# Attention scores and row maxima issued one unit ahead, across step boundaries, with the slot order on the tensor and vector engines rearranged

A Trainium2 kernel in raw Bass, reviewed for correctness before it was run.

## The reference

~~~python
import numpy as np
import jax
import jax.numpy as jnp
def _softmax(x, axis=-1):
    return jax.nn.softmax(x, axis=axis)
def _gelu(x):
    return jax.nn.gelu(x, approximate=True)
def _silu(x):
    return jax.nn.silu(x)
def _sigmoid(x):
    return jax.nn.sigmoid(x)
def _layernorm(x, axis=-1, eps=1e-05):
    m = jnp.mean(x, axis=axis, keepdims=True)
    v = jnp.var(x, axis=axis, keepdims=True)
    return (x - m) / jnp.sqrt(v + eps)
def _scatter_add(tgt, idx, src, axis=0):
    return tgt.at[idx].add(src)
def _segment_sum(src, seg, n):
    return jax.ops.segment_sum(src, seg, n)
kernel_name = 'mk_lm_tower_d1_tok_ids1024_r4_5a1593'
def setup_inputs(seed: int=0):
    np.random.seed(seed)
    _w = jnp.asarray
    def _rec_inputs():
        import jax
        import jax.numpy as jnp
        _rk = jax.random.key(seed)
        x = jax.random.randint(jax.random.fold_in(_rk, 1), (32, 128), 0, 50226, jnp.int32)
        return x
    x = _rec_inputs()
    def _L0_tok_setup():
        import jax, jax.numpy as jnp
        import numpy as np
        B, T, D, H, L, V = (8, 256, 256, 16, 4, 50257)
        HD = D // H
        DF = 4 * D
        EPS = 1e-05
        def _layernorm(x, w, b):
            m = jnp.mean(x, axis=-1, keepdims=True)
            v = jnp.mean((x - m) ** 2, axis=-1, keepdims=True)
            return (x - m) * jax.lax.rsqrt(v + EPS) * w + b
        key = jax.random.key(seed)
        ks = jax.random.split(key, 17)
        s = 0.02
        n = lambda k, shape: (jax.random.normal(k, shape) * s).astype(jnp.float32)
        return {'idx': jax.random.randint(ks[0], (B, T), 0, V), 'tok_emb': n(ks[1], (V, D)), 'pos_emb': n(ks[2], (T, D)), 'wq': n(ks[3], (L, D, D)), 'wk': n(ks[4], (L, D, D)), 'wv': n(ks[5], (L, D, D)), 'w_proj': n(ks[6], (L, D, D)), 'b_proj': jnp.zeros((L, D), jnp.float32), 'ln1_w': jnp.ones((L, D), jnp.float32), 'ln1_b': jnp.zeros((L, D), jnp.float32), 'ln2_w': jnp.ones((L, D), jnp.float32), 'ln2_b': jnp.zeros((L, D), jnp.float32), 'w1': n(ks[7], (L, D, DF)), 'b1': jnp.zeros((L, DF), jnp.float32), 'w2': n(ks[8], (L, DF, D)), 'b2': jnp.zeros((L, D), jnp.float32)}
    _L0_tok_all = _L0_tok_setup()
    _L0_tok_in = {k: v for k, v in _L0_tok_all.items() if k in ('tok_emb', 'pos_emb', 'wq', 'wk', 'wv', 'w_proj', 'b_proj', 'ln1_w', 'ln1_b', 'ln2_w', 'ln2_b', 'w1', 'b1', 'w2', 'b2')}
    del _L0_tok_all
    def _L0_attn_setup():
        import jax, jax.numpy as jnp
        import numpy as np
        D_MODEL = 256
        N_HEADS = 16
        def get_freqs(seq, n_dim):
            inv = 1.0 / 10000.0 ** (jnp.arange(0, n_dim, 2, dtype=jnp.float32) / n_dim)
            pos = jnp.arange(seq, dtype=jnp.float32)
            return pos[:, None] * inv[None, :]
        def rope(x, freq):
            xf = x.astype(jnp.float32)
            x1 = xf[..., 0::2]
            x2 = xf[..., 1::2]
            cos = jnp.cos(freq)[None, :, None, :]
            sin = jnp.sin(freq)[None, :, None, :]
            r1 = x1 * cos - x2 * sin
            r2 = x1 * sin + x2 * cos
            out = jnp.stack([r1, r2], axis=-1).reshape(x.shape)
            return out.astype(x.dtype)
        key = jax.random.key(seed)
        k1, k2, k3, k4, k5 = jax.random.split(key, 5)
        batch, seq = (2, 512)
        x = jax.random.normal(k1, (batch, seq, D_MODEL), dtype=jnp.float16)
        scale = jnp.float16(0.02)
        qw = jax.random.normal(k2, (D_MODEL, D_MODEL), dtype=jnp.float16) * scale
        kw = jax.random.normal(k3, (D_MODEL, D_MODEL), dtype=jnp.float16) * scale
        vw = jax.random.normal(k4, (D_MODEL, D_MODEL), dtype=jnp.float16) * scale
        ow = jax.random.normal(k5, (D_MODEL, D_MODEL), dtype=jnp.float16) * scale
        return {'x': x, 'qw': qw, 'kw': kw, 'vw': vw, 'ow': ow}
    _L0_attn_all = _L0_attn_setup()
    _L0_attn_in = {k: v for k, v in _L0_attn_all.items() if k in ('qw', 'kw', 'vw', 'ow')}
    del _L0_attn_all
    def _L0_ffn_setup():
        import jax, jax.numpy as jnp
        import numpy as np
        S, B, D, E, C, FF = (512, 4, 256, 8, 512, 1024)
        N = S * B
        key = jax.random.key(seed)
        ks = jax.random.split(key, 7)
        return {'hidden_states': jax.random.normal(ks[0], (S, B, D), dtype=jnp.float32), 'combine_weights': jax.random.uniform(ks[1], (N, E), dtype=jnp.float32), 'top_idx': jax.random.randint(ks[2], (C, E), 0, N, dtype=jnp.int64), 'W1': jax.random.normal(ks[3], (E, D, FF), dtype=jnp.float32) * (1.0 / np.sqrt(D)), 'b1': jnp.zeros((E, FF), dtype=jnp.float32), 'W2': jax.random.normal(ks[4], (E, FF, D), dtype=jnp.float32) * (1.0 / np.sqrt(FF)), 'b2': jnp.zeros((E, D), dtype=jnp.float32)}
    _L0_ffn_all = _L0_ffn_setup()
    _L0_ffn_in = {k: v for k, v in _L0_ffn_all.items() if k in ('combine_weights', 'top_idx', 'W1', 'b1', 'W2', 'b2')}
    del _L0_ffn_all
    return {'x': x, 'L0_tok_tok_emb': _L0_tok_in['tok_emb'], 'L0_tok_pos_emb': _L0_tok_in['pos_emb'], 'L0_tok_wq': _L0_tok_in['wq'], 'L0_tok_wk': _L0_tok_in['wk'], 'L0_tok_wv': _L0_tok_in['wv'], 'L0_tok_w_proj': _L0_tok_in['w_proj'], 'L0_tok_b_proj': _L0_tok_in['b_proj'], 'L0_tok_ln1_w': _L0_tok_in['ln1_w'], 'L0_tok_ln1_b': _L0_tok_in['ln1_b'], 'L0_tok_ln2_w': _L0_tok_in['ln2_w'], 'L0_tok_ln2_b': _L0_tok_in['ln2_b'], 'L0_tok_w1': _L0_tok_in['w1'], 'L0_tok_b1': _L0_tok_in['b1'], 'L0_tok_w2': _L0_tok_in['w2'], 'L0_tok_b2': _L0_tok_in['b2'], 'L0_attn_qw': _L0_attn_in['qw'], 'L0_attn_kw': _L0_attn_in['kw'], 'L0_attn_vw': _L0_attn_in['vw'], 'L0_attn_ow': _L0_attn_in['ow'], 'L0_ffn_combine_weights': _L0_ffn_in['combine_weights'], 'L0_ffn_top_idx': _L0_ffn_in['top_idx'], 'L0_ffn_W1': _L0_ffn_in['W1'], 'L0_ffn_b1': _L0_ffn_in['b1'], 'L0_ffn_W2': _L0_ffn_in['W2'], 'L0_ffn_b2': _L0_ffn_in['b2']}
def reference(x, L0_tok_tok_emb, L0_tok_pos_emb, L0_tok_wq, L0_tok_wk, L0_tok_wv, L0_tok_w_proj, L0_tok_b_proj, L0_tok_ln1_w, L0_tok_ln1_b, L0_tok_ln2_w, L0_tok_ln2_b, L0_tok_w1, L0_tok_b1, L0_tok_w2, L0_tok_b2, L0_attn_qw, L0_attn_kw, L0_attn_vw, L0_attn_ow, L0_ffn_combine_weights, L0_ffn_top_idx, L0_ffn_W1, L0_ffn_b1, L0_ffn_W2, L0_ffn_b2):
    import jax
    import jax.numpy as jnp
    def _L0_tok_ref(idx, tok_emb, pos_emb, wq, wk, wv, w_proj, b_proj, ln1_w, ln1_b, ln2_w, ln2_b, w1, b1, w2, b2):
        import jax, jax.numpy as jnp
        import numpy as np
        B, T, D, H, L, V = (8, 256, 256, 16, 4, 50257)
        HD = D // H
        DF = 4 * D
        EPS = 1e-05
        def _layernorm(x, w, b):
            m = jnp.mean(x, axis=-1, keepdims=True)
            v = jnp.mean((x - m) ** 2, axis=-1, keepdims=True)
            return (x - m) * jax.lax.rsqrt(v + EPS) * w + b
        b, t = idx.shape
        x = tok_emb[idx] + pos_emb[:t]
        causal_mask = jnp.tril(jnp.ones((t, t), dtype=bool))
        scale = jnp.asarray(D, x.dtype) ** (-0.5)
        for l in range(L):
            h = _layernorm(x, ln1_w[l], ln1_b[l])
            q = (h @ wq[l]).reshape(b, t, H, HD)
            k = (h @ wk[l]).reshape(b, t, H, HD)
            v = (h @ wv[l]).reshape(b, t, H, HD)
            scores = jnp.einsum('bthd,bshd->bhts', q, k) * scale
            scores = jnp.where(causal_mask, scores, -jnp.inf)
            attn = jax.nn.softmax(scores, axis=-1)
            ctx = jnp.einsum('bhts,bshd->bthd', attn, v).reshape(b, t, D)
            x = x + (ctx @ w_proj[l] + b_proj[l])
            h2 = _layernorm(x, ln2_w[l], ln2_b[l])
            ff = jax.nn.relu(h2 @ w1[l] + b1[l]) @ w2[l] + b2[l]
            x = x + ff
        return x
    def _L0_attn_ref(x, qw, kw, vw, ow):
        import jax, jax.numpy as jnp
        import numpy as np
        D_MODEL = 256
        N_HEADS = 16
        def get_freqs(seq, n_dim):
            inv = 1.0 / 10000.0 ** (jnp.arange(0, n_dim, 2, dtype=jnp.float32) / n_dim)
            pos = jnp.arange(seq, dtype=jnp.float32)
            return pos[:, None] * inv[None, :]
        def rope(x, freq):
            xf = x.astype(jnp.float32)
            x1 = xf[..., 0::2]
            x2 = xf[..., 1::2]
            cos = jnp.cos(freq)[None, :, None, :]
            sin = jnp.sin(freq)[None, :, None, :]
            r1 = x1 * cos - x2 * sin
            r2 = x1 * sin + x2 * cos
            out = jnp.stack([r1, r2], axis=-1).reshape(x.shape)
            return out.astype(x.dtype)
        batch, seq, dim = x.shape
        n_heads = N_HEADS
        n_dim = dim // n_heads
        Q = (x @ qw).reshape(batch, seq, n_heads, n_dim)
        K = (x @ kw).reshape(batch, seq, n_heads, n_dim)
        V = (x @ vw).reshape(batch, seq, n_heads, n_dim)
        freq = get_freqs(seq, n_dim)
        Q = rope(Q, freq)
        K = rope(K, freq)
        Q = jnp.transpose(Q, (0, 2, 1, 3))
        K = jnp.transpose(K, (0, 2, 1, 3))
        V = jnp.transpose(V, (0, 2, 1, 3))
        score = Q @ jnp.swapaxes(K, -1, -2) / jnp.sqrt(jnp.float16(dim))
        score = score.astype(jnp.float32)
        mask = jnp.tril(jnp.ones((1, 1, seq, seq), dtype=jnp.float32))
        score = score - 10000000000.0 * (1.0 - mask)
        weights = jax.nn.softmax(score, axis=-1)
        attn = weights @ V.astype(jnp.float32)
        merged = jnp.transpose(attn, (0, 2, 1, 3)).reshape(batch, seq, dim)
        out = merged @ ow.astype(jnp.float32)
        return out
    def _L0_ffn_ref(hidden_states, combine_weights, top_idx, W1, b1, W2, b2):
        import jax, jax.numpy as jnp
        import numpy as np
        S, B, D, E, C, FF = (512, 4, 256, 8, 512, 1024)
        N = S * B
        s, b, d = hidden_states.shape
        x = hidden_states.reshape(-1, d)
        tok = top_idx.T
        gathered = x[tok]
        h = jax.nn.gelu(jnp.einsum('ecd,edf->ecf', gathered, W1) + b1[:, None, :])
        out_e = jnp.einsum('ecf,efd->ecd', h, W2) + b2[:, None, :]
        e_ids = jnp.arange(tok.shape[0])[:, None]
        w = combine_weights[tok, e_ids]
        weighted = (out_e * w[..., None]).reshape(-1, d)
        out = jnp.zeros_like(x).at[tok.reshape(-1)].add(weighted)
        return out.reshape(s, b, d)
    h = _L0_tok_ref(x, L0_tok_tok_emb, L0_tok_pos_emb, L0_tok_wq, L0_tok_wk, L0_tok_wv, L0_tok_w_proj, L0_tok_b_proj, L0_tok_ln1_w, L0_tok_ln1_b, L0_tok_ln2_w, L0_tok_ln2_b, L0_tok_w1, L0_tok_b1, L0_tok_w2, L0_tok_b2)
    h = h + _L0_attn_ref(_layernorm(h, axis=-1), L0_attn_qw, L0_attn_kw, L0_attn_vw, L0_attn_ow)
    h = h + _L0_ffn_ref(_layernorm(h, axis=-1), L0_ffn_combine_weights, L0_ffn_top_idx, L0_ffn_W1, L0_ffn_b1, L0_ffn_W2, L0_ffn_b2)
    return h
_drawn_inputs = setup_inputs
def setup_inputs(seed=0):
    import zlib
    import numpy as np
    out = dict(_drawn_inputs(seed))
    spreads = {'L0_tok_b_proj': (0.0, 0.1),
     'L0_tok_ln1_w': (1.0, 0.2),
     'L0_tok_ln1_b': (0.0, 0.1),
     'L0_tok_ln2_w': (1.0, 0.2),
     'L0_tok_ln2_b': (0.0, 0.1),
     'L0_tok_b1': (0.0, 0.1),
     'L0_tok_b2': (0.0, 0.1),
     'L0_ffn_b1': (0.0, 0.1),
     'L0_ffn_b2': (0.0, 0.1)}
    factors = {'L0_tok_wq': 8.0, 'L0_tok_wk': 8.0, 'L0_attn_qw': 29.187, 'L0_attn_kw': 27.552}
    for name, (base, spread) in spreads.items():
        noise = np.random.default_rng([zlib.crc32(name.encode()), seed]).standard_normal(out[name].shape)
        drawn = base * np.exp(spread * noise) if base else spread * noise
        out[name] = jnp.asarray(drawn.astype(out[name].dtype))
    for name, factor in factors.items():
        out[name] = (out[name] * factor).astype(out[name].dtype)
    return out
~~~

## The kernel before

This version passed the check below.

Parts that the change does not touch are left out, as marked.

~~~python
from contextlib import ExitStack
import concourse.bass as bass
from concourse import mybir
F32 = mybir.dt.float32
F16 = mybir.dt.float16
BF16 = mybir.dt.bfloat16
I32 = mybir.dt.int32
U32 = mybir.dt.uint32
ALU = mybir.AluOpType
ACT = mybir.ActivationFunctionType
AX_X = mybir.AxisListType.X
P = 128
NB, T = 32, 128
D = 256
KD = D // P
H, HD = 16, 16
PAIRS = H // 2
L = 4
FF = 4 * D
KF = FF // P
GB = 4
NG = NB // GB
N5 = GB * T
TOWER = L * NG
INST = TOWER + NG
UNITS = GB * H // 4
SLOTS = UNITS
HV = 2 * HD + 1
E, CAP = 8, 512
MB = 16
NCH = E * CAP // P
HOT = 256
EPS = 1e-5
WS = 16.0
LOADS = 12 * 16
SPLITS = 6
SCORE = 1.0 / (WS * WS * 16.0)
A_TOWER = [("t", 0, 2), ("t", 1, 3), ("q", 0, 4), ("q", 1, 5), ("k", 0, 6), ("k", 1, 7), ("v", 0, 8), ("v", 1, 9)]
A_ROTARY = [("t", 0, 2), ("t", 1, 3), ("q", 0, 4), ("qs", 0, 5), ("q", 1, 6), ("qs", 1, 7),
            ("k", 0, 8), ("ks", 0, 9), ("k", 1, 10), ("ks", 1, 11), ("v", 0, 12), ("v", 1, 13)]
C_TOWER = [("ct", 0, 1), ("ct", 1, 2), ("pj", 0, 3), ("pj", 1, 4), ("t", 0, 6), ("t", 1, 7)] + \
          [("f1", j, 8 + j // 2) for j in range(KF)] + [("f2", 0, 12), ("f2", 1, 14)]
C_ROTARY = C_TOWER[:4]
LN_C_SLOT = 4
def tower_model_kernel(nc, ids, tok_emb, pos_emb, wq, wk, wv, w_proj, b_proj, ln1_w, ln1_b, ln2_w, ln2_b,
# ... lines 46 to 48 left out
    def sb(name, shape, dt):
        return ctx.enter_context(nc.sbuf_tensor(name, shape, dt))
    def psum(name, shape):
        return ctx.enter_context(nc.psum_tensor(name, shape, F32))
    def sem(name):
        return ctx.enter_context(nc.semaphore(name))
# ... lines 55 to 128 left out
    stack_d = nc.dram_tensor("stack_d", (2, 2, P, 2, 2, N5), F16).ap()
    tokens_d = nc.dram_tensor("tokens_d", (MB * T, D), F32).ap()
# ... lines 131 to 174 left out
    def hc(n, rotary):
        return n * 2 + 10 * TOWER if rotary else n * 12
    def wait(eng, s, value):
        if not isinstance(value, int) or value > 0:
            eng.wait_ge(s, value)
# ... lines 180 to 206 left out
    def a_uses(A, slot):
        return uses({"t": A_TOWER, "r": A_ROTARY, None: []}[A], slot)
    def c_uses(C, slot):
        return uses({"t": C_TOWER, "r": C_ROTARY, None: []}[C], slot)
    def group(g):
# ... lines 212 to 214 left out
    PASSES = ((0, 0), (1, 0), (0, 1))
    E_USES = [("t", 0), ("t", 1)] + [("f1", j) for j in range(KF)] + [("f2", 0), ("f2", 1)]
    U_E, H_E = uc(INST, True), hc(INST, True)
# ... lines 218 to 227 left out
    def _(sp):
# ... lines 229 to 244 left out
        load_layer(0)
        def step(n, par, ga, gc, la, lc, A, B, C, prep):
            for which in range(2):
                if A is None:
                    continue
                if A == "t":
                    sp.wait_ge(a_free, ua(n, False) + 4 + 2 * which)
                    sp.nop(nofuse=True)
                else:
                    sp.wait_ge(r_lo, (n - TOWER) * 4 + 2 + 2 * which)
                    sp.nop(nofuse=True)
                wait(sp, st_q, n * 128)
                sp.nop(nofuse=True)
                wait(sp, st_k, n * 256)
                sp.nop(nofuse=True)
                sp.dma_start(stack_d[par, which], qk_hl[:, which]).then_inc(st_out, 16)
                sp.wait_ge(st_out, n * 32 + 16 * (which + 1))
                sp.nop(nofuse=True)
                wait(sp, st_ready, (n - 1) * UNITS)
                sp.nop(nofuse=True)
                for c in range(4):
                    for j in range(2):
                        if which == 0:
                            rows = stack_d[par, 0, :, j, c // 2, :].rearrange("(i p) n -> p i n", p=32)
                            sp.dma_start(qs[32 * c:32 * c + 32, par, 4 * j:4 * j + 4, :], rows).then_inc(st_q, 16)
                        else:
                            for e in range(2):
                                r = 32 * c + HD * e
                                rows = stack_d[par, 1, :, j, c % 2, :].rearrange("(i e p) n -> e p i n", e=2, p=HD)[e]
                                sp.dma_start(ks[r:r + HD, par, 4 * j:4 * j + 4, e, :], rows).then_inc(st_k, 16)
            if prep == "c":
                sp.wait_ge(s_w1, la + 1)
# ... lines 277 to 299 left out
        for g in range(MB // GB, NG):
            sp.dma_start(out[g * GB:(g + 1) * GB].rearrange("b t d -> t b d"), group(g)).then_inc(s_out, 16)
        def expert(e, par, k):
            one = bass.ds(e, 1)
            sp.wait_ge(m_l1, e)
# ... lines 305 to 310 left out
            sp.nop(nofuse=True)
            sp.dma_start(e_row[par][:], e_b2[one, :].broadcast_to([P, D])).then_inc(m_row[par], 16)
        sp.wait_ge(c_free, U_E)
        sp.nop(nofuse=True)
# ... lines 315 to 334 left out
    def _(pool):
# ... lines 336 to 340 left out
        nc.gpsimd.memset(vs[:], 1.0).then_inc(s_zero, 1)
        nc.gpsimd.memset(ks[:], 0.0).then_inc(s_zero, 1)
        pool.wait_ge(s_zero, 3)
        def inv_std(mv, ve, rs, s_mv, s_ve, s_rs, n):
# ... lines 345 to 349 left out
        def add_contexts(b, q):
            pool.wait_ge(o_free, b * 8 + q + 1)
            dst = cx[:, q // 2, P * (q % 2):P * (q % 2) + P].rearrange("p (h d) -> p h d", d=HD)
            nc.gpsimd.tensor_tensor(dst, o_hl[:, :, 0, :], o_hl[:, :, 1, :], ALU.add).then_inc(o_ctx, 1)
        def add_row(row, g, done):
            pool.nop(nofuse=True)
            nc.gpsimd.tensor_tensor(group(g), group(g), row[:, :].unsqueeze(1).broadcast_to([P, GB, D]), ALU.add).then_inc(done, 1)
        def step(n, par, ga, gc, la, lc, A, B, C, prep):
            b, c = n - 1, n - 2
            for s in range(SLOTS):
# ... lines 360 to 363 left out
                for k, kind, j in a_uses(A, s):
                    if kind in ("qs", "ks"):
                        r = (n - TOWER) * 4 + 2 * (kind == "ks") + j
                        pool.wait_ge(a_free, ua(n, True) + k + 1)
                        wait(pool, r_lo, r)
                        nc.gpsimd.tensor_tensor(rot, rot_a, rot_b, ALU.add).then_inc(r_sum, 1)
                if B:
                    pool.wait_ge(p_exp, b * UNITS + s + 1)
                    wait(pool, pv, b * UNITS + s - 3)
                    flat = pr[:, s % 4].rearrange("p h t -> p (h t)")
                    nc.gpsimd.tensor_tensor(pr_lo[:, s % 4].rearrange("p h t -> p (h t)"), flat, hi_view(flat),
# ... lines 375 to 382 left out
                if C == "t" and s == LN_C_SLOT:
                    inv_std(c_mv, c_ve, c_rs, c_mvs, c_ves, c_rstd, c)
                if C == "t" and s == LN_C_SLOT + 2:
                    pool.wait_ge(c_xn, c * GB + GB)
                    add_row(row2, gc, s_row2)
# ... lines 388 to 404 left out
    def _(act):
        def step(n, par, ga, gc, la, lc, A, B, C, prep):
            b, c = n - 1, n - 2
            for s in range(SLOTS):
                for k, kind, j in a_uses(A, s):
                    if kind in ("t", "v") or A == "t":
                        act.wait_ge(a_ready, ua(n, A == "r") + k + 1)
                    if kind == "t":
                        nc.scalar.activation(a_xt[:, j, 0, :], ps_a[:, :], ACT.Copy).then_inc(a_hi, 1)
                    elif kind == "v":
                        if j == 0:
                            wait(act, pv, (n - 1) * UNITS)
                        src = ps_a[:, :].rearrange("p (b h d) -> p b h d", b=2, h=H)
                        nc.scalar.activation(vs[:, par, 2 * j:2 * j + 2, :, 0:HD], src, ACT.Copy,
                                             scale=1.0 if A == "t" else WS).then_inc(a_hi, 1)
                    elif A == "t":
                        w = int(kind == "k")
                        wait(act, st_out, n * 32)
                        if kind == "q" and j == 0:
                            act.wait_ge(s_bias_a, la * 2 + 2)
                        nc.scalar.activation(qk_hl[:, w, j, 0, :], ps_a[:, :], ACT.Identity,
                                             bias=bqk[:, 2 * w + j:2 * w + j + 1]).then_inc(a_hi, 1)
                if B:
                    act.wait_ge(st_ready, b * UNITS + s + 1)
                    wait(act, pv, b * UNITS + s - 3)
                    nc.scalar.activation(pr[:, s % 4], ps_st[s % 2][:], ACT.Exp, scale=SCORE).then_inc(p_exp, 1)
                for k, kind, j in a_uses(A, s):
                    if kind in ("qs", "ks"):
                        w = int(kind == "ks")
                        r = (n - TOWER) * 4 + 2 * w + j
                        act.wait_ge(r_sum, r + 1)
                        act.wait_ge(st_out, n * 32)
                        nc.scalar.activation(qk_hl[:, w, j, 0, :], rot, ACT.Copy).then_inc(r_hi, 1)
                for k, kind, j in c_uses(C, s):
                    if kind in ("pj", "f2"):
                        continue
                    act.wait_ge(c_ready, uc(c, C == "r") + k + 1)
                    bank = ps_c[k % 2]
                    if kind == "ct":
                        nc.scalar.activation(cxt[:, j, 0, :], bank[:, :], ACT.Copy).then_inc(c_hi, 1)
                    elif kind == "t":
                        nc.scalar.activation(c_xt[:, j, 0, :], bank[:, :], ACT.Copy).then_inc(c_hi, 1)
                    else:
                        if j == 0:
                            act.wait_ge(s_bias_c, lc * 3 + 3)
                        nc.scalar.activation(hid[:, 0, j, :], bank[:, :], ACT.Relu, bias=b1c[:, j:j + 1]).then_inc(c_hi, 1)
        walk(act, step)
        act.wait_ge(m_b1, 16)
        def expert(e, par, k_):
            for k, (kind, j) in enumerate(E_USES):
                if kind == "f2":
                    continue
                act.wait_ge(c_ready, ue(e) + k + 1)
                if kind == "t":
                    nc.scalar.activation(c_xt[:, j, 0, :], ps_c[k % 2][:, :], ACT.Copy).then_inc(c_hi, 1)
                else:
                    act.wait_ge(c_free, ue(e) + k - 1)
                    nc.scalar.activation(act32[:, j % 2, :], ps_c[k % 2][:, :], ACT.Gelu_apprx_tanh,
                                         scale=1.0 / WS, bias=e_b1c[:, bass.ds(e, 1), j:j + 1].rearrange("p a b -> p (a b)")).then_inc(c_hi, 1)
        experts(act, expert)
    @block.tensor
    def _(pe):
        mm = nc.tensor.matmul
        def step(n, par, ga, gc, la, lc, A, B, C, prep):
            b, c, pb = n - 1, n - 2, 1 - par
            UA, UC = ua(n, A == "r"), uc(c, C == "r")
            def tok(bb):
                return slice(T * bb, T * bb + T)
            def scores(u):
                bb, quad = u // 4, u % 4
                dst = ps_s[u % 2]
                wait(pe, mx, b * UNITS + u - 1)
                mm(dst[:], ident16[:], mask_ts[:, :].unsqueeze(1).broadcast_to([P, 4, T]), start=True, stop=False)
                for i in range(2):
                    p = 2 * quad + i
                    last = mm(dst[:, 2 * i:2 * i + 2, :], qs[:, pb, p, tok(bb)], ks[:, pb, p, :, tok(bb)], start=False, stop=i == 1)
                last.then_inc(s_ready, 1)
            def scores_t(u):
                bb, quad = u // 4, u % 4
                dst = ps_st[u % 2]
                pe.wait_ge(mx, b * UNITS + u + 1)
                wait(pe, p_exp, b * UNITS + u - 1)
                mm(dst[:], ident16[:], mask_st[:, :].unsqueeze(1).broadcast_to([P, 4, T]), start=True, stop=False)
                for h in range(4):
                    p = 2 * quad + h // 2
                    mm(dst[:, h, :], negm[:, u % 4, h:h + 1].broadcast_to([P, T]), ident16[:], start=False, stop=False)
                    last = mm(dst[:, h, :], ks[:, pb, p, h % 2, tok(bb)], qs[:, pb, p, tok(bb)], start=False, stop=h == 3)
                last.then_inc(st_ready, 1)
            def times_v(i, pi, u):
                bb, quad = u // 4, u % 4
                pe.wait_ge(p_lo, i * UNITS + u + 1)
                if u % 2 == 0:
                    wait(pe, o_free, i * 8 + u // 2)
                for h in range(4):
                    dst = o_ps[:, 4 * (u % 2) + h, :]
                    v = vs[:, pi, bb, 4 * quad + h, :]
                    mm(dst, hi_view(pr[:, u % 4, h, :]), v, start=True, stop=False)
                    last = mm(dst, pr_lo[:, u % 4, h, :], v, start=False, stop=True)
                last.then_inc(pv, 1)
            def a_use(k, kind, j):
                wait(pe, a_free, UA + k)
                if kind == "t":
                    if j == 0:
                        pe.wait_ge(a_xn, n * GB + GB)
                        if prep == "a":
                            pe.wait_ge(s_bias_a, la * 2 + 2)
                    for bb in range(GB):
                        last = nc.tensor.transpose(ps_a[:, tok(bb)], a_x[:, bb, P * j:P * j + P], ident)
                elif kind == "v":
                    for i in range(2):
                        t = tok(2 * j + i)
                        terms = [(kt, hw, hx) for kt in range(KD) for hw, hx in (PASSES if A == "t" else ((0, 0), (0, 1)))]
                        for z, (kt, hw, hx) in enumerate(terms):
                            w = wa[:, 2, hw, kt, :] if A == "t" else fw[:, 2, kt, :]
                            last = mm(ps_a[:, D * i:D * i + D], a_xt[:, kt, hx, t], w, start=z == 0, stop=z == len(terms) - 1)
                else:
                    if kind == "q" and j == 0:
                        pe.wait_ge(s_wa, la + 1) if A == "t" else pe.wait_ge(s_fws, 4)
                    terms = [(kt, hw, hx) for kt in range(KD) for hw, hx in (PASSES if A == "t" else ((0, 0), (0, 1)))]
                    m = {"q": 0, "k": 1, "qs": 4, "ks": 5}[kind]
                    for z, (kt, hw, hx) in enumerate(terms):
                        w = (wa[:, m, hw, kt, :] if A == "t" else fw[:, m, kt, :])[:, P * j:P * j + P]
                        last = mm(ps_a[:, :], w, a_xt[:, kt, hx, :], start=z == 0, stop=z == len(terms) - 1)
                last.then_inc(a_ready, 1)
            def c_use(k, kind, j):
                bank = ps_c[k % 2]
                if kind != "f2":
                    wait(pe, c_free, UC + max(k - 1, 0))
                if kind == "ct":
                    if j == 0:
                        pe.wait_ge(o_ctx, c * 8 + 8)
                    for bb in range(GB):
                        last = nc.tensor.transpose(bank[:, tok(bb)], cx[:, bb, P * j:P * j + P], ident)
                elif kind == "pj":
                    if j == 0:
                        pe.wait_ge(c_free, UC + 2)
                        if C == "t":
                            pe.wait_ge(s_wp, lc + 1)
                    for i in range(2):
                        t = tok(2 * j + i)
                        terms = [(kt, hw, hx) for kt in range(KD) for hw, hx in (PASSES if C == "t" else ((0, 0), (0, 1)))]
                        for z, (kt, hw, hx) in enumerate(terms):
                            w = wp[:, hw, kt, :] if C == "t" else fw[:, 3, kt, :]
                            last = mm(bank[:, D * i:D * i + D], cxt[:, kt, hx, t], w, start=z == 0, stop=z == len(terms) - 1)
                elif kind == "t":
                    if j == 0:
                        pe.wait_ge(c_xn, c * GB + GB)
                    for bb in range(GB):
                        last = nc.tensor.transpose(bank[:, tok(bb)], c_x[:, bb, P * j:P * j + P], ident)
                elif kind == "f1":
                    if j == 0:
                        pe.wait_ge(c_free, UC + 6)
                        pe.wait_ge(s_w1, lc + 1)
                    last = feed_1(bank, w1s, j)
                last.then_inc(c_ready, 1)
            if prep == "a":
                bias_products_a(n, la)
            for s in range(SLOTS):
                if B:
                    if s == 0:
                        pe.wait_ge(st_q, b * 128 + 128)
                        pe.wait_ge(st_k, b * 256 + 256)
                    scores(s)
                for use in a_uses(A, s):
                    a_use(*use)
                if B:
                    scores_t(s)
                for use in c_uses(C, s):
                    if use[1] != "f2":
                        c_use(*use)
                if C == "t" and s >= 12:
                    j, i = (s - 12) // 2, s % 2
                    k = 14 + j
                    if s == 12:
                        pe.wait_ge(c_lo, c * KF + KF)
                        pe.wait_ge(s_w2, lc + 1)
                    if i == 0:
                        pe.wait_ge(c_free, UC + k - 1)
                    last = feed_2(ps_c[k % 2], w2s, 2 * j + i, i)
                    if i == 1:
                        last.then_inc(c_ready, 1)
                if s == 0 and C:
                    times_v(c, par, UNITS - 1)
                elif s and B:
                    times_v(b, pb, s - 1)
            if prep == "c":
                bias_products_c(n, la)
        def feed_1(bank, w, j):
            terms = [(kt, hw, hx) for kt in range(KD) for hw, hx in PASSES]
            for z, (kt, hw, hx) in enumerate(terms):
                last = mm(bank[:, :], w[:, hw, kt, P * j:P * j + P], c_xt[:, kt, hx, :], start=z == 0, stop=z == len(terms) - 1)
            return last
        def feed_2(bank, w, bb, i):
            terms = [(kt, hw, hx) for kt in range(KF) for hw, hx in PASSES]
            for z, (kt, hw, hx) in enumerate(terms):
                last = mm(bank[:, D * i:D * i + D], hid[:, hx, kt, T * bb:T * bb + T], w[:, hw, kt, :],
                          start=z == 0, stop=z == len(terms) - 1)
            return last
        def bias_products_a(n, l):
            pe.wait_ge(s_ld, l * LOADS + LOADS)
            wait(pe, a_free, ua(n, False))
            for m in range(3):
                for j in range(KD):
                    for kt in range(KD):
                        col = 2 * m + j
                        last = mm(ps_a[:, col:col + 1], raw_a[:, m, kt, P * j:P * j + P], raw_v[:, 1, kt:kt + 1],
                                  start=kt == 0, stop=kt == KD - 1)
            last.then_inc(s_bias_pe, 1)
        def bias_products_c(n, l):
            pe.wait_ge(a_free, ua(n, False) + len(A_TOWER))
            for kt in range(KD):
                mm(ps_a[:, 0:D], bv[:, kt:kt + 1].broadcast_to([P, P]), raw_p[:, kt, :], start=kt == 0, stop=kt == KD - 1)
            for j in range(KF):
                for kt in range(KD):
                    last = mm(ps_a[:, D + j:D + j + 1], raw_1[:, kt, P * j:P * j + P], raw_v[:, 3, kt:kt + 1],
                              start=kt == 0, stop=kt == KD - 1)
            last.then_inc(s_bias_pe, 1)
# ... lines 622 to 624 left out
        walk(pe, step)
        def expert(e, par, k_):
            for k, (kind, j) in enumerate(E_USES):
                bank = ps_c[k % 2]
                pe.wait_ge(c_free, ue(e) + k - 1)
                if kind == "t":
                    if j == 0:
                        pe.wait_ge(m_x[par], k_ * 64 + 64)
                    for ch in range(CAP // P):
                        last = nc.tensor.transpose(bank[:, T * ch:T * ch + T], e_x[par][:, ch, P * j:P * j + P], ident)
                elif kind == "f1":
                    if j == 0:
                        pe.wait_ge(c_free, ue(e) + 2)
                        pe.wait_ge(m_l1, e + 1)
                    last = feed_1(bank, e_w1s[par], j)
                else:
                    if j == 0:
                        pe.wait_ge(c_free, ue(e) + 2 + KF)
                        pe.wait_ge(m_l2, e + 1)
                    for i in range(2):
                        last = feed_2(bank, e_w2s[par], 2 * j + i, i)
                last.then_inc(c_ready, 1)
        experts(pe, expert)
        pe.wait_ge(m_w, E * 4)
        pe.wait_ge(c_free, ue(E))
        for b in range(MB):
# ... lines 651 to 654 left out
            for ch in range(NCH):
                for hl in range(2):
                    last = mm(ps_c[b % 2][:, 0:D], hot[b * T // HOT % 2][:, ch, n0:n0 + T], wout[:, ch, hl, :],
                              start=ch + hl == 0, stop=ch + hl == NCH)
            last.then_inc(c_ready, 1)
    @block.vector
    def _(dve):
        V = nc.vector
        ln_a = (a_st, a_mv, a_rs, a_x, a_stat, a_mvs, a_rstd, a_xn)
        ln_c = (c_st, c_mv, c_rs, c_x, c_stat, c_mvs, c_rstd, c_xn)
        def stats(ln, n, g):
# ... lines 666 to 669 left out
            for i in range(GB):
                dve.wait_ge(s_st, n * GB + i + 1)
                dve.nop(nofuse=True)
                V.bn_aggr(mv[:, i, :], st[:, i, :]).then_inc(s_mv, 1)
        def normalise(ln, n, g, dst=None):
            st, mv, rs, xn, s_st, s_mv, s_rs, s_xn = ln
            dve.wait_ge(s_rs, n + 1)
            for i in range(GB):
                V.tensor_scalar((dst or xn)[:, i, :], x[:, bass.ds(g * GB + i, 1), :].rearrange("p a d -> p (a d)"),
                                mv[:, i, 0:1], rs[:, i:i + 1], ALU.subtract, ALU.mult).then_inc(s_xn, 1)
        def split_lo(dst, raw, scale, hi):
            return V.scalar_tensor_tensor(out=dst, in0=raw, scalar=scale, in1=hi, op0=ALU.mult, op1=ALU.subtract)
        def prep_a(n, l):
            dve.wait_ge(s_ld, l * LOADS + LOADS)
            wait(dve, a_ready, ua(n, False))
            V.tensor_scalar(lnw16[:], raw_v[:, 0:4:2, :], WS, None, ALU.mult).then_inc(s_ln16, 1)
            dve.wait_ge(s_ln16, l + 1)
# ... lines 687 to 695 left out
        def prep_p(c, l):
            wait(dve, c_ready, uc(c, False) + 4)
            V.tensor_scalar(wp[:, 0], raw_p[:], WS, None, ALU.mult).then_inc(s_wh, 1)
            dve.wait_ge(s_wh, l * SPLITS + 3)
            split_lo(wp[:, 1], raw_p[:], WS, wp[:, 0]).then_inc(s_wp, 1)
        def prep_1(c, l):
            wait(dve, c_ready, uc(c, False) + 14)
            for kt in range(KD):
                V.tensor_scalar(w1s[:, 0, kt, :], raw_1[:, kt, :], lnw16[:, 1, kt:kt + 1], None, ALU.mult).then_inc(s_wh, 1)
# ... lines 705 to 708 left out
        def prep_2(n, c, l):
            wait(dve, c_ready, uc(c, False) + 16)
            dve.wait_ge(s_bias_pe, l * 2 + 2)
            wait(dve, s_row1, c + 1)
            wait(dve, s_row2, c + 1)
            wait(dve, c_hi, hc(c, False) + 12)
            V.tensor_tensor(row1[:], ps_a[:, 0:D], raw_rows[:, 0, :], ALU.add).then_inc(s_bias_c, 1)
            V.tensor_copy(row2[:], raw_rows[:, 1, :]).then_inc(s_bias_c, 1)
            V.tensor_tensor(b1c[:], ps_a[:, D:D + KF], raw_b1[:], ALU.add).then_inc(s_b1, 1)
            dve.wait_ge(s_b1, l + 1)
            V.tensor_scalar(b1c[:], b1c[:], WS, None, ALU.mult).then_inc(s_bias_c, 1)
            dve.wait_ge(s_ld2, l * 16 + 16)
            V.tensor_scalar(w2s[:, 0], raw_2, WS, None, ALU.mult).then_inc(s_wh, 1)
            dve.wait_ge(s_wh, l * SPLITS + 6)
            split_lo(w2s[:, 1], raw_2, WS, w2s[:, 0]).then_inc(s_w2, 1)
        def prep_r():
            dve.wait_ge(s_fw, 64)
            for m in range(2):
                src = fw[:, m].rearrange("p k (n two) -> p k n two", two=2)
                dst = fw[:, 4 + m].rearrange("p k (n two) -> p k n two", two=2)
                V.tensor_scalar(dst[:, :, :, 0], src[:, :, :, 1], -1.0, None, ALU.mult).then_inc(s_fws, 1)
                V.tensor_copy(dst[:, :, :, 1], src[:, :, :, 0]).then_inc(s_fws, 1)
        def step(n, par, ga, gc, la, lc, A, B, C, prep):
            b, c = n - 1, n - 2
            UA, UC = ua(n, A == "r"), uc(c, C == "r")
            def contexts(i, q):
                dve.wait_ge(pv, i * UNITS + 2 * q + 2)
                V.reciprocal(rec[:], o_ps[:, :, 2 * HD]).then_inc(o_rec, 1)
                dve.wait_ge(o_rec, i * 8 + q + 1)
                wait(dve, o_ctx, i * 8 + q)
                V.tensor_tensor(o_hl[:].rearrange("p h a d -> p h (a d)"), o_ps[:, :, 0:2 * HD],
                                rec[:, :].unsqueeze(2).broadcast_to([P, 8, 2 * HD]), ALU.mult).then_inc(o_free, 1)
            def rotary_lo(kind, j):
                w = int(kind == "ks")
                r = (n - TOWER) * 4 + 2 * w + j
                dve.wait_ge(r_hi, r + 1)
                V.tensor_tensor(qk_hl[:, w, j, 1, :], rot, qk_hl[:, w, j, 0, :], ALU.subtract).then_inc(r_lo, 1)
            for s in range(SLOTS):
                if s == 0 and A:
                    if isinstance(n, int) and n < 2:
                        position(n)
                    stats(ln_a, n, ga)
                if B:
                    dve.wait_ge(s_ready, b * UNITS + s + 1)
                    V.tensor_reduce(negm[:, s % 4, :], ps_s[s % 2][:], AX_X, ALU.max, negate=True).then_inc(mx, 1)
                if s == 0 and C:
                    contexts(c, 7)
                if s == 0 and A:
                    wait(dve, a_ready, UA)
                    normalise(ln_a, n, ga)
                if s == 1 and prep == "a":
                    prep_a(n, la)
                if s == 1 and prep == "r":
                    prep_r()
                for k, kind, j in a_uses(A, s - 1):
                    if kind in ("qs", "ks"):
                        rotary_lo(kind, j)
                for k, kind, j in a_uses(A, s):
                    if kind in ("t", "v") or A == "t":
                        dve.wait_ge(a_hi, ha(n, A == "r") + (k + 1 if A == "t" or kind == "t" else k - 7))
                    if kind == "t":
                        V.tensor_tensor(a_xt[:, j, 1, :], ps_a[:, :], a_xt[:, j, 0, :], ALU.subtract).then_inc(a_free, 1)
                    elif kind == "v":
                        src = ps_a[:, :].rearrange("p (h d) -> p h d", d=HD)
                        v = vs[:, par, 2 * j:2 * j + 2, :, :].rearrange("p b h v -> p (b h) v")
                        V.scalar_tensor_tensor(out=v[:, :, HD:2 * HD], in0=src, scalar=1.0 if A == "t" else WS,
                                               in1=v[:, :, 0:HD], op0=ALU.mult, op1=ALU.subtract).then_inc(a_free, 1)
                    elif A == "t":
                        w = int(kind == "k")
                        V.scalar_tensor_tensor(out=qk_hl[:, w, j, 1, :], in0=ps_a[:, :], scalar=bqk[:, 2 * w + j:2 * w + j + 1],
                                               in1=qk_hl[:, w, j, 0, :], op0=ALU.add, op1=ALU.subtract).then_inc(a_free, 1)
                    else:
                        r = (n - TOWER) * 4 + 2 * (kind[0] == "k") + j
                        dve.wait_ge(a_ready, UA + k + 1)
                        wait(dve, r_sum, r)
                        table = sin16 if kind[1:] else cos16
                        V.tensor_tensor((rot_b if kind[1:] else rot_a).rearrange("p (b t) -> p b t", t=T),
                                        ps_a[:, :].rearrange("p (b t) -> p b t", t=T),
                                        table.unsqueeze(1).broadcast_to([P, GB, T]), ALU.mult).then_inc(a_free, 1)
                if B and s >= 2 and s % 2 == 0:
                    contexts(b, s // 2 - 1)
                for k, kind, j in c_uses(C, s):
                    if kind == "f2":
                        continue
                    bank = ps_c[k % 2]
                    if kind == "pj":
                        dve.wait_ge(c_ready, UC + k + 1)
                        if C == "t":
                            dve.wait_ge(s_row1, c + 1)
                        residual(bank, gc, j, WS * WS if C == "t" else WS)
                        continue
                    order = k + 1 if k < 2 else k - 1
                    dve.wait_ge(c_hi, hc(c, C == "r") + order)
                    if kind == "ct":
                        V.tensor_tensor(cxt[:, j, 1, :], bank[:, :], cxt[:, j, 0, :], ALU.subtract).then_inc(c_free, 1)
                    elif kind == "t":
                        V.tensor_tensor(c_xt[:, j, 1, :], bank[:, :], c_xt[:, j, 0, :], ALU.subtract).then_inc(c_free, 1)
                    else:
                        V.tensor_scalar(act32[:, j % 2, :], bank[:, :], b1c[:, j:j + 1], 0.0, ALU.add, ALU.max).then_inc(c_free, 1)
                        dve.wait_ge(c_free, UC + k + 1)
                        V.tensor_tensor(hid[:, 1, j, :], act32[:, j % 2, :], hid[:, 0, j, :], ALU.subtract).then_inc(c_lo, 1)
                if C == "t" and s == LN_C_SLOT:
                    dve.wait_ge(c_free, UC + 4)
                    stats(ln_c, c, gc)
                if C == "t" and s == LN_C_SLOT + 1:
                    normalise(ln_c, c, gc)
                if C == "t" and s in (13, 15):
                    j = (s - 13) // 2
                    dve.wait_ge(c_ready, UC + 14 + j + 1)
                    dve.wait_ge(s_row2, c + 1)
                    residual(ps_c[j], gc, j, WS * WS)
                if prep == "c" and s == 8:
                    prep_p(c, la)
                if prep == "c" and s == 13:
                    prep_1(c, la)
            if prep == "c":
                prep_2(n, c, la)
        def residual(bank, g, j, scale):
            dst = x[:, bass.ds(g * GB + 2 * j, 2), :]
            V.scalar_tensor_tensor(out=dst, in0=bank[:, :].rearrange("p (b d) -> p b d", b=2), scalar=1.0 / scale, in1=dst,
                                   op0=ALU.mult, op1=ALU.add).then_inc(c_free, 1)
        def position(g):
            dve.wait_ge(s_emb[g], GB * 16)
            V.tensor_tensor(group(g), group(g), pos[:, :].unsqueeze(1).broadcast_to([P, GB, D]), ALU.add).then_inc(s_pos, 1)
# ... lines 833 to 851 left out
        dve.wait_ge(m_cw, NCH * 16)
        def expert(e, par, k_):
            dve.wait_ge(m_ld1, e * 16 + 16)
            V.tensor_scalar(e_w1s[par][:, 0], raw_1, WS, None, ALU.mult).then_inc(m_h1, 1)
            dve.wait_ge(m_h1, e + 1)
            split_lo(e_w1s[par][:, 1], raw_1, WS, e_w1s[par][:, 0]).then_inc(m_l1, 1)
            dve.wait_ge(m_ld2, e * 16 + 16)
            V.tensor_scalar(e_w2s[par][:, 0], e_raw2, WS, None, ALU.mult).then_inc(m_h2, 1)
            dve.wait_ge(m_h2, e + 1)
            split_lo(e_w2s[par][:, 1], e_raw2, WS, e_w2s[par][:, 0]).then_inc(m_l2, 1)
            for k, (kind, j) in enumerate(E_USES):
                bank = ps_c[k % 2]
                if kind == "t":
                    dve.wait_ge(c_hi, he(e) + k + 1)
                    V.tensor_tensor(c_xt[:, j, 1, :], bank[:, :], c_xt[:, j, 0, :], ALU.subtract).then_inc(c_free, 1)
                elif kind == "f1":
                    dve.wait_ge(c_hi, he(e) + k + 1)
                    V.tensor_copy(hid[:, 0, j, :], act32[:, j % 2, :]).then_inc(m_gh, 1)
                    dve.wait_ge(m_gh, e * KF + j + 1)
                    V.tensor_tensor(hid[:, 1, j, :], act32[:, j % 2, :], hid[:, 0, j, :], ALU.subtract).then_inc(c_free, 1)
                else:
                    dve.wait_ge(c_ready, ue(e) + k + 1)
                    if j == 0:
                        dve.wait_ge(m_row[par], k_ * 16 + 16)
                    for i in range(2):
                        done = V.scalar_tensor_tensor(out=e_tmp[:, 2 * j + i, :], in0=bank[:, D * i:D * i + D], scalar=1.0 / WS,
                                                      in1=e_row[par][:], op0=ALU.mult, op1=ALU.add)
                        done.then_inc(m_o if i == 0 else c_free, 1)
                    for i in range(2):
# ... lines 881 to 885 left out
                        w = e_cw[:, bass.ds(ch, 1), bass.ds(e, 1)].rearrange("p a b -> p (a b)")
                        dst = wout[:, bass.ds(ch, 1), :, :].rearrange("p c h n -> p (c h) n")
                        V.tensor_scalar(dst[:, 0, :], e_tmp[:, 2 * j + i, :], w, None, ALU.mult).then_inc(m_wh, 1)
                        dve.wait_ge(m_wh, e * 4 + 2 * j + i + 1)
                        split_lo(dst[:, 1, :], e_tmp[:, 2 * j + i, :], w, dst[:, 0, :]).then_inc(m_w, 1)
        experts(dve, expert)
        dve.wait_ge(m_idxf, 1)
# ... lines 893 to 908 left out
_INS = ['x', 'L0_tok_tok_emb', 'L0_tok_pos_emb', 'L0_tok_wq', 'L0_tok_wk', 'L0_tok_wv', 'L0_tok_w_proj', 'L0_tok_b_proj',
# ... lines 910 to 926 left out
def kernel(**inputs):
# ... lines 928 to 933 left out
    for name in _INS + ["consts"]:
        a = _constants() if name == "consts" else _np.ascontiguousarray(inputs[name])
        arrays[f"in_{name}_dram"] = a
        args.append(nc.dram_tensor(f"in_{name}_dram", a.shape, _mybir.dt.from_np(a.dtype), kind="ExternalInput").ap())
    args.append(nc.dram_tensor("out_0_dram", (NB, T, D), _mybir.dt.from_np(_np.dtype("float32")), kind="ExternalOutput").ap())
# ... lines 939 to 942 left out
~~~

## The change

The change takes the round trip between score matmuls and row maxima out of each slot. In slot s the tensor engine now issues `scores(b, pb, s + 1)`, and in slot 15 it issues unit 0 of the group that stage A has just produced, so `scores_t(s)` finds its maxima ready. The vector engine follows with `maxima` one unit ahead. `times_v` and `contexts` move earlier in their slots, and the two feed-forward evacuations of a slot free both banks before the low halves are computed.

~~~diff
--- before.py
+++ after.py
@@ -469,16 +469,19 @@
             b, c, pb = n - 1, n - 2, 1 - par
             UA, UC = ua(n, A == "r"), uc(c, C == "r")
             def tok(bb):
                 return slice(T * bb, T * bb + T)
-            def scores(u):
+            def scores(i, pi, u):
                 bb, quad = u // 4, u % 4
                 dst = ps_s[u % 2]
-                wait(pe, mx, b * UNITS + u - 1)
+                if u == 0:
+                    pe.wait_ge(st_q, i * 128 + 128)
+                    pe.wait_ge(st_k, i * 256 + 256)
+                wait(pe, mx, i * UNITS + u - 1)
                 mm(dst[:], ident16[:], mask_ts[:, :].unsqueeze(1).broadcast_to([P, 4, T]), start=True, stop=False)
-                for i in range(2):
-                    p = 2 * quad + i
-                    last = mm(dst[:, 2 * i:2 * i + 2, :], qs[:, pb, p, tok(bb)], ks[:, pb, p, :, tok(bb)], start=False, stop=i == 1)
+                for z in range(2):
+                    p = 2 * quad + z
+                    last = mm(dst[:, 2 * z:2 * z + 2, :], qs[:, pi, p, tok(bb)], ks[:, pi, p, :, tok(bb)], start=False, stop=z == 1)
                 last.then_inc(s_ready, 1)
             def scores_t(u):
                 bb, quad = u // 4, u % 4
                 dst = ps_st[u % 2]
@@ -559,17 +562,20 @@
                 last.then_inc(c_ready, 1)
             if prep == "a":
                 bias_products_a(n, la)
             for s in range(SLOTS):
-                if B:
-                    if s == 0:
-                        pe.wait_ge(st_q, b * 128 + 128)
-                        pe.wait_ge(st_k, b * 256 + 256)
-                    scores(s)
                 for use in a_uses(A, s):
                     a_use(*use)
                 if B:
                     scores_t(s)
+                if s < SLOTS - 1 and B:
+                    scores(b, pb, s + 1)
+                elif s == SLOTS - 1 and A:
+                    scores(n, par, 0)
+                if s == 0 and C:
+                    times_v(c, par, UNITS - 1)
+                elif s and B:
+                    times_v(b, pb, s - 1)
                 for use in c_uses(C, s):
                     if use[1] != "f2":
                         c_use(*use)
                 if C == "t" and s >= 12:
@@ -582,12 +588,8 @@
                         pe.wait_ge(c_free, UC + k - 1)
                     last = feed_2(ps_c[k % 2], w2s, 2 * j + i, i)
                     if i == 1:
                         last.then_inc(c_ready, 1)
-                if s == 0 and C:
-                    times_v(c, par, UNITS - 1)
-                elif s and B:
-                    times_v(b, pb, s - 1)
             if prep == "c":
                 bias_products_c(n, la)
         def feed_1(bank, w, j):
             terms = [(kt, hw, hx) for kt in range(KD) for hw, hx in PASSES]
@@ -730,8 +732,11 @@
                 V.tensor_copy(dst[:, :, :, 1], src[:, :, :, 0]).then_inc(s_fws, 1)
         def step(n, par, ga, gc, la, lc, A, B, C, prep):
             b, c = n - 1, n - 2
             UA, UC = ua(n, A == "r"), uc(c, C == "r")
+            def maxima(i, u):
+                dve.wait_ge(s_ready, i * UNITS + u + 1)
+                V.tensor_reduce(negm[:, u % 4, :], ps_s[u % 2][:], AX_X, ALU.max, negate=True).then_inc(mx, 1)
             def contexts(i, q):
                 dve.wait_ge(pv, i * UNITS + 2 * q + 2)
                 V.reciprocal(rec[:], o_ps[:, :, 2 * HD]).then_inc(o_rec, 1)
                 dve.wait_ge(o_rec, i * 8 + q + 1)
@@ -747,13 +752,16 @@
                 if s == 0 and A:
                     if isinstance(n, int) and n < 2:
                         position(n)
                     stats(ln_a, n, ga)
-                if B:
-                    dve.wait_ge(s_ready, b * UNITS + s + 1)
-                    V.tensor_reduce(negm[:, s % 4, :], ps_s[s % 2][:], AX_X, ALU.max, negate=True).then_inc(mx, 1)
+                if s < SLOTS - 1 and B:
+                    maxima(b, s + 1)
+                elif s == SLOTS - 1 and A:
+                    maxima(n, 0)
                 if s == 0 and C:
                     contexts(c, 7)
+                if s >= 2 and s % 2 == 0 and B:
+                    contexts(b, s // 2 - 1)
                 if s == 0 and A:
                     wait(dve, a_ready, UA)
                     normalise(ln_a, n, ga)
                 if s == 1 and prep == "a":
@@ -784,10 +792,8 @@
                         table = sin16 if kind[1:] else cos16
                         V.tensor_tensor((rot_b if kind[1:] else rot_a).rearrange("p (b t) -> p b t", t=T),
                                         ps_a[:, :].rearrange("p (b t) -> p b t", t=T),
                                         table.unsqueeze(1).broadcast_to([P, GB, T]), ALU.mult).then_inc(a_free, 1)
-                if B and s >= 2 and s % 2 == 0:
-                    contexts(b, s // 2 - 1)
                 for k, kind, j in c_uses(C, s):
                     if kind == "f2":
                         continue
                     bank = ps_c[k % 2]
@@ -804,8 +810,10 @@
                     elif kind == "t":
                         V.tensor_tensor(c_xt[:, j, 1, :], bank[:, :], c_xt[:, j, 0, :], ALU.subtract).then_inc(c_free, 1)
                     else:
                         V.tensor_scalar(act32[:, j % 2, :], bank[:, :], b1c[:, j:j + 1], 0.0, ALU.add, ALU.max).then_inc(c_free, 1)
+                for k, kind, j in c_uses(C, s):
+                    if kind == "f1":
                         dve.wait_ge(c_free, UC + k + 1)
                         V.tensor_tensor(hid[:, 1, j, :], act32[:, j % 2, :], hid[:, 0, j, :], ALU.subtract).then_inc(c_lo, 1)
                 if C == "t" and s == LN_C_SLOT:
                     dve.wait_ge(c_free, UC + 4)
~~~

## The check

The check is the build for the chip, then a run in the instruction-level simulator with its race detector on. The run must end, and the outputs must be finite and agree with the reference within bounds. The ways it can end:

A. it passes
B. a data race: two accesses to the same memory (SBUF, PSUM or DRAM) that nothing orders, a PSUM bank conflict among them
C. a semaphore race: a wait that different increments can meet, or an increment or clear that is not ordered with a wait and can change what the wait sees
D. deadlock or hang: instructions wait on each other for ever, whether the build finds the cycle, the simulator stops, or the run times out
E. NaN or inf turns up in an output or on the way
F. wrong values: finite, but they differ from the reference by more than the check allows
G. a read of memory that was never written or still holds another tile's data, or an access out of bounds
H. the build refuses the kernel: no space, an operand or instruction that the hardware rules do not allow, or a check of the builder such as low-precision accumulation
I. the chip stops the program with an error

## The review, before the run

**Cross-step hand-over (`scores(n, par, 0)` in slot 15).** PE waits for `st_q` at n·128+128 and `st_k` at n·256+256. SP issues 8 q DMAs (128) and 16 k DMAs (256) per step, so the totals are exact.
- SP's own waits are met before slot 15. For the stack DMAs, those on other engines are `a_free` at UA+4 and UA+6 (DVE slots 5 and 7), or `r_lo` (DVE slot 12 at the latest), and `st_ready` at (n-1)·16 (previous step).
- SP's prep "c" work comes after the stack DMAs of its step, so there is no cycle there.
- The parity is right: stage A of step n fills `par`. Step n+2 refills it only after `st_ready` reaches (n+1)·16, which follows every read of group n.

**Edges of the walk.** In step 0, B is false and A is set, so only unit 0 of group 0 is issued. In step 40, A is None and nothing is issued ahead. PE and DVE use the same conditions, so `s_ready` and `mx` each gain 16 per group.

**`ps_s`.** `scores(u)` waits for `mx` at i·16+u-1, meaning maxima u-2 is done. For unit 0 this is n·16-1, which is maxima 14 of group n-1, the last reader of bank 0. For n = 0 the value is negative and `wait` skips it.

**`negm`.** `maxima(u)` waits for `scores(u)`. On PE that follows `scores_t(u-1)`, hence also the reader of the same quarter, `scores_t(u-4)`. Safe.

**`pr`, `pr_lo`, `ps_st`, `o_ps`, `vs`.** The guards (`pv`, `p_exp`, `o_free`) are unchanged, and `times_v` keeps its unit order.

**Deadlock, slot by slot.**
- PE slot s needs maxima(s) and a_use evacuation from DVE slot s-1, and `p_lo` from Pool slot s-1.
- DVE `contexts` in even s needs `times_v(s-1)` of PE slot s. Unit s-1 is then odd, so it has no `o_free` wait.
- For odd s, `o_free` comes from DVE slot s-1, and from `contexts(c, 7)` in slot 0 for s = 1.
- Rotary sums wait for `r_lo` values produced one slot earlier (for example r = 1 in slot 7, from DVE slot 6).
- C uses now follow `times_v`. Nothing `times_v(s-1)` needs comes from C uses of slot s.
- The Pool lines for `add_contexts` are not shown. If they stand at the head of slot 0 and behind the `p_lo` subtract of the later even slots, they close no cycle.

**Feed-forward split.** Each slot from 8 to 11 has uses k and k+1. The first loop writes `act32[0]` and `act32[1]` and raises `c_free` to UC+k+2. The second loop waits for each write before reading it.
- PE's bank waits at `UC + max(k - 1, 0)` still cover both the ACT and the DVE readers, because DVE waits for `c_hi` first.
- `c_lo` still gains 8 per group, so `c * KF + KF` is met in DVE slot 11.
- The double buffer is just large enough.

**Least trusted place: reuse of `act32` across slots.** The subtract for j = 0 in slot 8 reads `act32[0]`, and the `tensor_scalar` for j = 2 in slot 9 overwrites it. Before, DVE's wait on the `c_free` of j = 1, issued after that read, stood between them. Now, from slot 8 to 9 and from 10 to 11, only DVE program order does in a step with A = "t" and without prep "c". From 9 to 10 the `o_rec` wait in `contexts` intervenes.

This is a write after a read on one in-order engine. The Trainium skill's VectorE page has the next op start only once the pipe empties, and its warning concerns read after write, which remains guarded. It should be safe unless the detector demands a semaphore here too.

**Numerics and build.** Operands, accumulation order and flags are unchanged. `start=True` still opens each bank's group, and no other group uses that bank meanwhile. There are no new buffers, and the names `i`, `z` and `pi` are consistent.

Chances: A 0.70, B 0.17, C 0.02, D 0.06, E 0.01, F 0.02, G 0.01, H 0.01, I 0.00.

Forecast: A

## The result

The version failed with a data race.

~~~text
RaceCondition: Single-core race (core 0)
WRITE(act32) without proper synchronization with prior op READ(act32) which is DVE instruction #160, but this WRITE is only synchronized with DVE instructions through #159.
Prior Instruction I-15136 : DVE TensorTensor wait:S[c_free]>=R[DVE_tmp_15133] out=[dt.float16@hid_set+4096:[[8192, 128], [1, 512]]] in=[dt.float32@act32_set:[[1024, 128], [1, 512]], dt.float16@hid_set:[[8192, 128], [1, 512]]] op=AluOpType.subtract  update:S[c_lo]++1
Current Instruction I-15152 : DVE TensorScalarPtr wait:S[c_hi]>=R[DVE_tmp_15149] out=[dt.float32@act32_set:[[1024, 128], [1, 512]]] in=[dt.float32@ps_c0_set:[[512, 128], [1, 512]], dt.float32@b1c_set+2:[[8, 128], [1, 1]], 0] op0=AluOpType.add reverse0=False op1=AluOpType.max reverse1=False apply_transpose=False is_tensor_scalar_addr=False is_scalar_tensor_tensor=False is_tensor_tensor_scan=False negate_second_output=False  update:S[c_free]++1
~~~

## The repair

A later version passed the same check. Against the failing version:

~~~diff
--- before.py
+++ after.py
@@ -804,18 +804,19 @@
                         residual(bank, gc, j, WS * WS if C == "t" else WS)
                         continue
                     order = k + 1 if k < 2 else k - 1
                     dve.wait_ge(c_hi, hc(c, C == "r") + order)
                     if kind == "ct":
                         V.tensor_tensor(cxt[:, j, 1, :], bank[:, :], cxt[:, j, 0, :], ALU.subtract).then_inc(c_free, 1)
                     elif kind == "t":
                         V.tensor_tensor(c_xt[:, j, 1, :], bank[:, :], c_xt[:, j, 0, :], ALU.subtract).then_inc(c_free, 1)
                     else:
+                        wait(dve, c_lo, c * KF + max(j - 1, 0))
                         V.tensor_scalar(act32[:, j % 2, :], bank[:, :], b1c[:, j:j + 1], 0.0, ALU.add, ALU.max).then_inc(c_free, 1)
                 for k, kind, j in c_uses(C, s):
                     if kind == "f1":
                         dve.wait_ge(c_free, UC + k + 1)
                         V.tensor_tensor(hid[:, 1, j, :], act32[:, j % 2, :], hid[:, 0, j, :], ALU.subtract).then_inc(c_lo, 1)
                 if C == "t" and s == LN_C_SLOT:
                     dve.wait_ge(c_free, UC + 4)
                     stats(ln_c, c, gc)
                 if C == "t" and s == LN_C_SLOT + 1:
~~~

## Why

The fault is the reuse of the two-deep buffer `act32` between feed-forward slots on the vector engine. The offsets in the message identify the pair.

- **Prior read.** `hid` holds 2 × 8 × 512 values per partition, so `hid_set+4096` is `hid[:, 1, 0, :]`. This is the j = 0 subtract, reading `act32[:, 0, :]`.
- **Current write.** `b1c_set+2` is `b1c[:, 2:3]`, so this is the j = 2 `tensor_scalar`. In `C_TOWER` a use `("f1", j, 8 + j // 2)` has k = 6 + j. So j = 2 is k = 8, which reads `ps_c[0]` and writes `act32[:, 0, :]`.

The j = 0 use belongs to slot 8 and the j = 2 use to slot 9. After the change DVE issues, in slot 8:

1. `tensor_scalar` for j = 0, then for j = 1, each adding to `c_free`.
2. A wait for `c_free` at UC+7, then the j = 0 subtract, which adds to `c_lo`.
3. A wait for `c_free` at UC+8, then the j = 1 subtract.

The last of these waits proves that the j = 1 `tensor_scalar` has finished. That instruction stands directly before the j = 0 subtract, which fits "#160" and "only synchronized with DVE instructions through #159". The match of #159 to that instruction is inferred from code order.

With prep "c", `prep_p` at the end of slot 8 waits for `s_wh`, raised by an instruction behind both subtracts, so the pair is covered in such a step. In every other step with A = "t" slot 9 brings no later knowledge:

- `maxima(b, 10)` waits for `s_ready`. PE's path to it had waited at most for `mx` of maxima 9 and the `a_free` of slot 8's A use, which DVE issues before the C uses of slot 8.
- The tower's A use of slot 9 follows PE's wait for the `a_free` of slot 8's A use, which also comes before those C uses.
- The j = 2 `tensor_scalar` waits for `c_hi` at order 7. ACT got that bank from PE, which had waited for `c_free` at UC + 8 - 1 = UC+7, the j = 0 `tensor_scalar`.
- `c_lo` is the only semaphore that the subtract itself raises, and in the code shown only PE waits for it, in slot 12.

So in a step with A = "t" and without prep "c" DVE program order alone stands between the read and the overwrite, and the detector does not accept that.

Before the change, each f1 use ran write, wait, subtract in turn. The j = 1 wait at UC+8 then followed the j = 0 subtract. It was met by an instruction behind that subtract, so it covered the read. Splitting the loop moved both writes ahead of both subtracts and lost this cover.

By the same count the pair j = 1 and j = 3 is open, and so is slot 10 to 11. From slot 9 to 10, the `o_rec` wait in `contexts` covers the reads. The tool reported one pair, so the others are a reading of the code, not a result.

The repair adds one line, `wait(dve, c_lo, c * KF + max(j - 1, 0))`, before the `tensor_scalar`. `c_lo` gains 8 per group, in order of j. For j = 2 the value is c·8+1, so the j = 0 subtract has completed. For j = 3 it is c·8+2. In general subtracts up to j-2 are done, exactly the last reader of the half about to be overwritten. The increments come from earlier DVE instructions, so the wait cannot block on itself. This is a true completion wait, so it cures the missing order. The repair holds no other line.

The waits in the message use registers, so they alone do not settle which group or step raised it; a step with prep "c" has this pair covered. The lookahead of `scores` and `maxima` is unchanged in the passing version, so it is not the fault.

## On a chip

Harm on a chip is not shown. In the code at least the j = 1 subtract and a `maxima` reduction lie between the read and the overwrite on one in-order engine, and the stale data that the Trainium skill's VectorE page reports with no semaphore was read after write, gone with one intervening op. That makes damage unlikely, but the page gives no measurement for an overwrite after a read, so this is a reading of the page and the code, not a run.

## The review in hindsight

The review found the exact place. It named `act32`, the j = 0 read in slot 8 and the j = 2 write in slot 9, the lost `c_free` wait and the sister pair from slot 10 to 11. It still forecast A, with B at 0.17.

"This is a write after a read on one in-order engine" is true. The step that went wrong is the conclusion drawn from it, "It should be safe unless the detector demands a semaphore here too." The forecast took it as likely that program order on DVE counts as order for the detector. No line of code closed that condition, so the suspicion was still open when the forecast was made.

The support it took from the VectorE page was also cut short. That page says the next op starts after the pipe empties, but adds that a next op that is not held starts earlier.

The code gave a hint before any run. DVE waits on its own increments between dependent instructions, as in `dve.wait_ge(o_rec, i * 8 + q + 1)` and `dve.wait_ge(s_wh, l * SPLITS + 3)`. Both guard a read after a write, so they show that the kernel does not lean on DVE order there, and for an overwrite after a read they are only a hint. The review had already shown that the wait which covered this pair no longer stood between its two instructions.

## What to carry to other kernels

When a loop of write, wait, read is split into all writes and then all reads, list which earlier reads each old wait covered by its position, and check that some wait still covers them. In this run the detector did not take program order on the vector engine as order: when an instruction there overwrites a buffer that an earlier one read, look for an explicit drain or a wait, direct or through another engine, that shows that read or a later compute instruction of the engine complete. In the passing version, with a buffer two deep and a counter that each read raises once in order of j, the wait at `c * KF + max(j - 1, 0)` before write j supplies it.
